# A change to a kernel

A Trainium2 kernel in Tile for eight cores. Each change is traced through the code before it is run; then its result is given, and at the end why.

## The inputs

From the reference program:

~~~python
kernel_name = 'mk_prb_d1_jaxref_r8_554655'
~~~

The reference program's inputs, by name, type and shape, before any split over the cores:

~~~text
L0_attn_hidden_states: bfloat16 [4, 512, 256]
L0_attn_Wi: bfloat16 [256, 256]
L0_attn_Wf: bfloat16 [256, 256]
L0_attn_Wg: bfloat16 [256, 256]
L0_attn_Wo: bfloat16 [256, 256]
L0_attn_gnorm_w: bfloat16 [256]
L0_ffn_w_router: bfloat16 [256, 128]
L0_ffn_w_gate: bfloat16 [256, 1024]
L0_ffn_w_up: bfloat16 [256, 1024]
L0_ffn_w_down: bfloat16 [128, 256]
L0_ffn_amplitudes: bfloat16 [128, 8, 2]
L0_ffn_expert_scale: bfloat16 [128]
L0_ffn_shared_w_gate: bfloat16 [256, 256]
L0_ffn_shared_w_up: bfloat16 [256, 256]
L0_ffn_shared_w_down: bfloat16 [256, 256]
~~~

## The kernel

This version passes the check below.

~~~python
from concourse import mybir, bass
from concourse.masks import make_identity
from concourse.replica_groups import logical_to_physical_core_id, get_dma_mask_from_physical, CoreAddress
F32 = mybir.dt.float32
BF = mybir.dt.bfloat16
ACT = mybir.ActivationFunctionType
OP = mybir.AluOpType
ET = mybir.EngineType
MARK = -float(2 ** 100)
def input_shard_spec():
    return {"L0_attn_hidden_states": (("core_a", "core_b"), "hbm", None)}
def route(arm, frm, to):
    base = arm.logical - arm.logical % 8
    src = logical_to_physical_core_id(base + frm, arm.node_id_4)
    dst = logical_to_physical_core_id(base + to, arm.node_id_4)
    a = CoreAddress.from_physical(dst)
    return a.pnc, a.rid, get_dma_mask_from_physical(src, dst)
def kernel(tc, ins, outs):
    nc = tc.nc
    x_d = ins["L0_attn_hidden_states"]
    out = outs[0]
    H, E, K, I = 256, 128, 8, 128
    V, A, P, G = nc.vector, nc.scalar, nc.tensor, nc.gpsimd
    with (
        tc.sbuf_pool(name="sb", bufs=1) as sb,
        tc.psum_pool(name="pm", bufs=1) as pm,
        tc.manual_schedule(engines={ET.PE, ET.DVE, ET.Activation, ET.Pool, ET.SP}),
    ):
        def T(name, shape, dt=BF):
            return sb.tile(shape, dt, name=name)
        def PS(bank, shape, dt=F32):
            return pm.tile(shape, dt, name="mm", offset=bank * 2048)
        carry = T("carry", [128, 2])
        every = [T(f"every{j}", [128, 8, H]) for j in range(2)]
        x = T("x", [128, 2, H])
        wr = T("wr", [128, 2, E])
        wf = T("wf", [128, 2, H])
        wi = T("wi", [128, 2, H])
        wg = T("wg", [128, 2, H])
        wo = T("wo", [128, 2, H])
        gn = T("gn", [128, 2])
        amp = T("amp", [128, K, 2])
        esc = T("esc", [128, 1])
        wgate = T("wgate", [128, 2, K * I])
        wup = T("wup", [128, 2, K * I])
        wdn = T("wdn", [128, H])
        sg = T("sg", [128, 2, 2 * I])
        su = T("su", [128, 2, 2 * I])
        sd = T("sd", [128, 2, H])
        def kp(ap):
            return ap.rearrange("(c p) n -> p c n", p=128)
        for j in range(2):
            nc.sync.dma_start(out=x[:, j, :], in_=x_d[0, j * 128:(j + 1) * 128, :])
        nc.sync.dma_start(out=wr[:], in_=kp(ins["L0_ffn_w_router"][:, :]))
        nc.sync.dma_start(out=wf[:], in_=kp(ins["L0_attn_Wf"][:, :]))
        nc.sync.dma_start(out=wi[:], in_=kp(ins["L0_attn_Wi"][:, :]))
        nc.sync.dma_start(out=wg[:], in_=kp(ins["L0_attn_Wg"][:, :]))
        nc.sync.dma_start(out=wo[:], in_=kp(ins["L0_attn_Wo"][:, :]))
        for n in range(2):
            s = slice(n * 512, (n + 1) * 512)
            nc.sync.dma_start(out=wgate[:, :, s], in_=kp(ins["L0_ffn_w_gate"][:, s]))
            nc.sync.dma_start(out=wup[:, :, s], in_=kp(ins["L0_ffn_w_up"][:, s]))
            if n == 0:
                nc.sync.dma_start(out=esc[:], in_=ins["L0_ffn_expert_scale"][:].rearrange("(p o) -> p o", o=1))
        nc.sync.dma_start(out=sg[:], in_=kp(ins["L0_ffn_shared_w_gate"][:, :]))
        nc.sync.dma_start(out=su[:], in_=kp(ins["L0_ffn_shared_w_up"][:, :]))
        nc.sync.dma_start(out=sd[:], in_=kp(ins["L0_ffn_shared_w_down"][:, :]))
        nc.sync.dma_start(out=wdn[:], in_=ins["L0_ffn_w_down"][:, :])
        ident = T("ident", [128, 128])
        ones = T("ones", [128, 128])
        mhalf = T("mhalf", [128, 2], F32)
        warm = T("warm", [128, 1], F32)
        zc = T("zc", [128, 2, E + 4], F32)
        o = T("o", [128, 2, 256])
        V.memset(ones[:], 1.0)
        epsc = T("epsc", [128, 1], F32)
        V.memset(epsc[:], 1e-5)
        V.memset(warm[:], 0.0)
        V.memset(mhalf[:], -0.5)
        V.memset(zc[:, :, E:], 3.0e38)
        V.memset(o[:, :, 255:256], 0.0)
        make_identity(nc, ident[:])
        A.activation(out=warm[:], in_=warm[:], func=ACT.Exp)
        spid = nc.partition_id([ET.SP, ET.Activation])
        wps = PS(0, [128, 128])
        def dummy(n):
            for _ in range(n):
                P.matmul(wps[:], lhsT=ones[:], rhs=ones[:], start=True, stop=True)
        dummy(18)
        with tc.collective(
            replica_groups=[list(range(8))],
            shared_outs=[carry[:], every[0][:, 1:8, :], every[1][:, 1:8, :]],
            sems=10,
        ) as cc:
            G.dma_start(out=gn[:], in_=ins["L0_attn_gnorm_w"][:].rearrange("(c p) -> p c", p=128))
            G.dma_start(out=amp[:], in_=ins["L0_ffn_amplitudes"][:, :, :])
            pid = V.partition_id()
            par = pid % 2
            st = T("st", [128, 2, 6], F32)
            mv = T("mv", [128, 2, 2], F32)
            vare = T("vare", [128, 2], F32)
            rstd = T("rstd", [128, 2], F32)
            negm = T("negm", [128, 2], F32)
            xn = T("xn", [128, 2, H])
            xT = T("xT", [128, 2, 256])
            xnT = T("xnT", [128, 2, 256])
            sbc = T("sbc", [128, E], F32)
            rep = T("rep", [128, 2, E + 4], F32)
            top = T("top", [128, 2, 8], F32)
            zs = T("zs", [128, 2], F32)
            ws = T("ws", [128, 2], F32)
            ex = T("ex", [128, 2, E], F32)
            wsel = T("wsel", [128, 2, E])
            den = T("den", [128, 2], F32)
            rden = T("rden", [128, 2], F32)
            V.bn_stats(out=st[:, 0, :], in_=x[:, 0, :])
            V.bn_aggr(out=mv[:, 0, :], in_=st[:, 0, :])
            V.bn_stats(out=st[:, 1, :], in_=x[:, 1, :])
            V.tensor_scalar(out=vare[:, 0:1], in0=mv[:, 0, 1:2], scalar1=1e-5, scalar2=None, op0=OP.add)
            V.bn_aggr(out=mv[:, 1, :], in_=st[:, 1, :])
            V.tensor_scalar(out=negm[:, 0:1], in0=mv[:, 0, 0:1], scalar1=-1.0, scalar2=None, op0=OP.mult)
            V.tensor_scalar(out=vare[:, 1:2], in0=mv[:, 1, 1:2], scalar1=1e-5, scalar2=None, op0=OP.add)
            V.tensor_scalar(out=negm[:, 1:2], in0=mv[:, 1, 0:1], scalar1=-1.0, scalar2=None, op0=OP.mult)
            for j in range(2):
                G.tensor_tensor(out=rstd[:, j:j + 1], in0=vare[:, j:j + 1], in1=mhalf[:, 0:1], op=OP.pow)
            gnf = T("gnf", [128, 2], F32)
            G.tensor_scalar(out=gnf[:], in0=gn[:], scalar1=-0.25, scalar2=1.0, op0=OP.mult, op1=OP.mult)
            def wtrans(w, nm, bank):
                wT = T(nm, [128, 2, H])
                p = PS(bank, [128, 2, H], BF)
                for c in range(2):
                    for r in range(2):
                        P.transpose(p[:, c, r * 128:(r + 1) * 128], w[:, r, c * 128:(c + 1) * 128], ident[:])
                return wT, p
            def xn_tile(j, bank):
                p = PS(bank, [128, 2, 128], BF)
                V.tensor_scalar(out=xn[:, j, :], in0=x[:, j, :], scalar1=negm[:, j:j + 1], scalar2=rstd[:, j:j + 1], op0=OP.add, op1=OP.mult)
                for c in range(2):
                    P.transpose(p[:, c, :], xn[:, j, c * 128:(c + 1) * 128], ident[:])
                return p
            xtp = [PS(1 + k, [128, 2, 128], BF) for k in range(2)]
            for j in range(2):
                for c in range(2):
                    P.transpose(xtp[j][:, c, :], x[:, j, c * 128:(c + 1) * 128], ident[:])
                A.copy(out=xT[:, :, j * 128:(j + 1) * 128], in_=xtp[j][:])
            dummy(2)
            sp = PS(3, [128, E])
            for c in range(2):
                P.matmul(sp[:], lhsT=ones[:], rhs=wr[:, c, :], start=c == 0, stop=c == 1)
            A.copy(out=sbc[:], in_=sp[:])
            zp = PS(4, [128, 2, E])
            for j in range(2):
                for c in range(2):
                    P.matmul(zp[:, j, :], lhsT=xT[:, c, j * 128:(j + 1) * 128], rhs=wr[:, c, :], start=c == 0, stop=c == 1)
            wfT, wfp = wtrans(wf, "wfT", 5)
            A.copy(out=wfT[:], in_=wfp[:])
            xnp0 = xn_tile(0, 6)
            V.scalar_tensor_tensor(out=zc[:, 0, 0:E], in0=sbc[:], scalar=negm[:, 0:1], in1=zp[:, 0, :], op0=OP.mult, op1=OP.add)
            wiT, wip = wtrans(wi, "wiT", 7)
            A.copy(out=wiT[:], in_=wip[:])
            xnp1 = xn_tile(1, 1)
            V.tensor_copy(out=xnT[:, :, 0:128], in_=xnp0[:])
            V.scalar_tensor_tensor(out=zc[:, 1, 0:E], in0=sbc[:], scalar=negm[:, 1:2], in1=zp[:, 1, :], op0=OP.mult, op1=OP.add)
            V.tensor_copy(out=xnT[:, :, 128:256], in_=xnp1[:])
            wgT, wgp = wtrans(wg, "wgT", 2)
            A.copy(out=wgT[:], in_=wgp[:])
            woT, wop = wtrans(wo, "woT", 3)
            for j in range(2):
                V.max(out=top[:, j, :], in_=zc[:, j, :])
            arg = T("arg", [128, 2, E], F32)
            for j in range(2):
                V.tensor_scalar(out=arg[:, j, :], in0=zc[:, j, 0:E], scalar1=top[:, j, 4:5], scalar2=rstd[:, j:j + 1], op0=OP.subtract, op1=OP.mult)
            for j in range(2):
                V.match_replace(out=rep[:, j, :], in_to_replace=top[:, j, :], in_values=zc[:, j, :], imm_value=MARK)
            def scale_wo():
                for c in range(2):
                    V.tensor_scalar(out=woT[:, c, :], in0=wop[:, c, :], scalar1=gnf[:, c:c + 1], scalar2=None, op0=OP.mult)
            tt = [T(f"tt{m}", [128, 2, 256], F32) for m in range(2)]
            gt = T("gt", [128, 2, 256], F32)
            si = T("si", [128, 2, 256], F32)
            nv = T("nv", [128, 2, 256], F32)
            o2 = T("o2", [128, 2, 256])
            ut = T("ut", [128, 2, 256])
            sgg = T("sgg", [128, 2, 256])
            def proj_half(p, q, wT, m):
                for c in range(2):
                    P.matmul(p[:, q, :], lhsT=wT[:, c, m * 128:(m + 1) * 128], rhs=xnT[:, c, :], start=c == 0, stop=c == 1)
            fi = [PS(4 + k, [128, 2, 256]) for k in range(2)]
            for m in range(2):
                proj_half(fi[m], 0, wfT, m)
                proj_half(fi[m], 1, wiT, m)
            sq = T("sq", [128, K, 2], F32)
            pp = T("pp", [128, K], F32)
            ps4 = T("ps4", [128, 4], F32)
            ps2 = T("ps2", [128, 2], F32)
            ps1 = T("ps1", [128, 1], F32)
            pr = T("pr", [128, 1], F32)
            mixf = T("mixf", [128, K], F32)
            mix = T("mix", [128, K])
            G.tensor_tensor(out=sq[:], in0=amp[:], in1=amp[:], op=OP.mult)
            G.tensor_tensor(out=pp[:], in0=sq[:, :, 0], in1=sq[:, :, 1], op=OP.add)
            G.tensor_tensor(out=ps4[:], in0=pp[:, 0:4], in1=pp[:, 4:8], op=OP.add)
            G.tensor_tensor(out=ps2[:], in0=ps4[:, 0:2], in1=ps4[:, 2:4], op=OP.add)
            G.tensor_tensor(out=ps1[:], in0=ps2[:, 0:1], in1=ps2[:, 1:2], op=OP.add)
            G.tensor_scalar(out=ps1[:], in0=ps1[:], scalar1=1e-8, scalar2=1.0, op0=OP.add, op1=OP.mult)
            def gates_si(m):
                V.scalar_tensor_tensor(out=si[:, m, :], in0=tt[m][:, 1, :], scalar=1.0, in1=fi[m][:, 1, :], op0=OP.add, op1=OP.mult)
            def gates_nv(m):
                V.scalar_tensor_tensor(out=nv[:, m, :], in0=tt[m][:, 0, :], scalar=1.0, in1=si[:, m, :], op0=OP.subtract, op1=OP.mult)
            for m in range(2):
                A.activation(out=tt[m][:], in_=fi[m][:], func=ACT.Tanh, scale=0.5)
                G.tensor_scalar(out=gt[:, m, :], in0=tt[m][:, 0, :], scalar1=0.5, scalar2=0.5, op0=OP.mult, op1=OP.add)
            for j in range(2):
                A.activation(out=ex[:, j, :], in_=arg[:, j, :], func=ACT.Exp, accum_out=zs[:, j:j + 1])
            A.activation(out=warm[:], in_=warm[:], func=ACT.Silu)
            gates_si(0)
            V.reciprocal(out=pr[:], in_=ps1[:])
            gates_nv(0)
            G.tensor_tensor(out=mixf[:], in0=pp[:], in1=esc[:].to_broadcast([128, K]), op=OP.mult)
            G.tensor_scalar(out=mix[:], in0=mixf[:], scalar1=pr[:, 0:1], scalar2=1.0, op0=OP.mult, op1=OP.mult)
            for j in range(2):
                V.scalar_tensor_tensor(out=wsel[:, j, :], in0=rep[:, j, 0:E], scalar=MARK, in1=ex[:, j, :], op0=OP.is_equal, op1=OP.mult, accum_out=ws[:, j:j + 1])
            gates_si(1)
            V.scalar_tensor_tensor(out=den[:], in0=zs[:], scalar=1e-8, in1=ws[:], op0=OP.mult, op1=OP.add)
            gates_nv(1)
            V.reciprocal(out=rden[:], in_=den[:])
            def gate_up(j, n, bg, bu):
                tj = slice(j * 128, (j + 1) * 128)
                s = slice(n * 512, (n + 1) * 512)
                g, u = PS(bg, [128, 512]), PS(bu, [128, 512])
                for c in range(2):
                    P.matmul(g[:], lhsT=xnT[:, c, tj], rhs=wgate[:, c, s], start=c == 0, stop=c == 1)
                for c in range(2):
                    P.matmul(u[:], lhsT=xnT[:, c, tj], rhs=wup[:, c, s], start=c == 0, stop=c == 1)
                return g, u
            def mm_gu(p, w, j, n):
                for c in range(2):
                    P.matmul(p[:], lhsT=xnT[:, c, j * 128:(j + 1) * 128], rhs=w[:, c, n * 512:(n + 1) * 512], start=c == 0, stop=c == 1)
            def act(nm, g):
                sgt = T("sgt" + nm, [128, 512])
                A.activation(out=sgt[:], in_=g[:], func=ACT.Silu)
                return sgt
            def mul(nm, sgt, u):
                bas = T("bas" + nm, [128, 4, 128])
                V.tensor_tensor(out=bas[:].rearrange("p a b -> p (a b)"), in0=sgt[:], in1=u[:], op=OP.mult)
                return bas
            def mul_c(nm, sgt, u, j):
                bas = T("bas" + nm, [128, 4, 128])
                for k in range(4):
                    V.scalar_tensor_tensor(out=bas[:, k, :], in0=u[:, k * 128:(k + 1) * 128], scalar=cj[:, j, 4 + k:5 + k],
                                           in1=sgt[:, k * 128:(k + 1) * 128], op0=OP.mult, op1=OP.mult)
                return bas
            tjs = [slice(j * 128, (j + 1) * 128) for j in range(2)]
            rs = T("rs", [128, 2], F32)
            rse = T("rse", [128, 2], F32)
            mT = T("mT", [128, 2, 128])
            shg = T("shg", [128, 2, 256])
            hT = T("hT", [128, 2, 256])
            apx = T("apx", [128, 2, H], F32)
            ub1 = T("ub1", [128, 512])
            wselT = T("wselT", [128, 2, 128])
            cj = T("cj", [128, 2, K], F32)
            diag = {}
            def mk_diag(j, n):
                diag[j, n] = T(f"diag{j}{n}", [128, 4, 128])
                G.affine_select(out=diag[j, n][:], in_=cj[:, j, n * 4:n * 4 + 4].unsqueeze(2).to_broadcast([128, 4, 128]),
                                compare_op=OP.is_equal, fill=0.0, base=0, pattern=[[0, 4], [-1, 128]], channel_multiplier=1)
            g00, u00 = gate_up(0, 0, 0, 1)
            gp = PS(2, [128, 2, 256])
            for m in range(2):
                proj_half(gp, m, wgT, m)
            g01, u01 = PS(6, [128, 512]), PS(7, [128, 512])
            mm_gu(g01, wgate, 0, 1)
            wtp = PS(4, [128, 2, 128], BF)
            for j in range(2):
                P.transpose(wtp[:, j, :], wsel[:, j, :], ident[:])
            V.tensor_copy(out=wselT[:], in_=wtp[:])
            mm_gu(u01, wup, 0, 1)
            g10, u10 = PS(5, [128, 512]), PS(4, [128, 512])
            mm_gu(g10, wgate, 1, 0)
            cp = PS(4, [128, 2, K])
            for j in range(2):
                P.matmul(cp[:, j, :], lhsT=wselT[:, j, :], rhs=mix[:], start=True, stop=True)
            def get_cj():
                V.tensor_tensor(out=cj[:], in0=cp[:], in1=rden[:].unsqueeze(2).to_broadcast([128, 2, K]), op=OP.mult)
            with tc.If(par == 0) as even:
                for m in range(2):
                    V.tensor_tensor_scan(out=o[:, m, :], data0=gt[:, m, :], data1=nv[:, m, :], initial=0.0, op0=OP.mult, op1=OP.add)
                    if m == 0:
                        get_cj()
            with even.Else():
                scale_wo()
                get_cj()
            for arm in tc.SwitchCoreId([ET.Pool], n=128):
                r = arm.logical % 8
                if r % 2 == 0:
                    pnc, rid, mask = route(arm, r, r + 1)
                    for m in range(2):
                        cc.remote_dma(carry[:, m:m + 1], o[:, m, 255:256], remote_sem=cc.sems[m], pid=pnc, routing_id=rid, dma_engine_mask=mask)
                else:
                    for m in range(2):
                        cc.wait_inc(cc.sems[m], bin(route(arm, r - 1, r)[2]).count("1"), acquire=[carry[:, m:m + 1]])
            for j, n in ((0, 0), (0, 1), (1, 0), (1, 1)):
                mk_diag(j, n)
            sgt00 = act("00", g00)
            sgt01 = act("01", g01)
            bas00 = mul("00", sgt00, u00)
            A.activation(out=sgg[:], in_=gp[:], func=ACT.Silu)
            sgt10 = act("10", g10)
            g11, u11 = PS(0, [128, 512]), PS(1, [128, 512])
            hg, hu = PS(6, [128, 2, 256]), PS(2, [128, 2, 256])
            mm_gu(g11, wgate, 1, 1)
            for m in range(2):
                proj_half(hg, m, sg, m)
            mm_gu(u11, wup, 1, 1)
            mm_gu(u10, wup, 1, 0)
            A.activation(out=shg[:], in_=hg[:], func=ACT.Silu)
            init = T("init", [128, 2], F32)
            with tc.If(par == 1) as odd:
                for m in range(2):
                    V.tensor_copy(out=init[:, m:m + 1], in_=carry[:, m:m + 1])
                    V.tensor_tensor_scan(out=o[:, m, :], data0=gt[:, m, :], data1=nv[:, m, :], initial=init[:, m:m + 1], op0=OP.mult, op1=OP.add)
            with odd.Else():
                scale_wo()
            for c in range(2):
                A.activation(out=o2[:, c, :], in_=o[:, c, :], func=ACT.Square)
            for m in range(2):
                proj_half(hu, m, su, m)
            bas01 = mul("01", sgt01, u01)
            mps = [PS(3, [128, 128]), PS(1, [128, 128])]
            fs = [PS(5, [128, H]), PS(7, [128, H])]
            rp = PS(6, [128, 2])
            aps = [None, None]
            def combo(j, n, b):
                for k in range(4):
                    P.matmul(mps[j][:], lhsT=b[:, k, :], rhs=diag[j, n][:, k, :], start=(n == 0 and k == 0), stop=(n == 1 and k == 3))
            def p_ap(j):
                for c in range(2):
                    P.matmul(aps[j][:], lhsT=ut[:, c, tjs[j]], rhs=woT[:, c, :], start=c == 0, stop=c == 1)
            def p_sd(j, last):
                for c in range(2):
                    P.matmul(fs[j][:], lhsT=hT[:, c, tjs[j]], rhs=sd[:, c, :], start=False, stop=last and c == 1)
            def h_mul(j):
                V.tensor_tensor(out=hT[:, :, tjs[j]], in0=shg[:, :, tjs[j]], in1=hu[:, :, tjs[j]], op=OP.mult)
            P.matmul(fs[0][:], lhsT=ident[:], rhs=x[:, 0, :], start=True, stop=False)
            for j in range(2):
                for c in range(2):
                    P.matmul(rp[:, j:j + 1], lhsT=o2[:, c, tjs[j]], rhs=ones[:, 0:1], start=c == 0, stop=c == 1)
            A.copy(out=ub1[:], in_=u11[:])
            A.activation(out=rse[:], in_=rp[:], func=ACT.Identity, scale=0.0625 / H, bias=epsc[:])
            sgt11 = act("11", g11)
            def p_ut(j):
                G.tensor_tensor(out=ut[:, :, tjs[j]], in0=o[:, :, tjs[j]], in1=sgg[:, :, tjs[j]], op=OP.mult)
            p_ut(0)
            G.tensor_tensor(out=rs[:, 0:1], in0=rse[:, 0:1], in1=mhalf[:, 0:1], op=OP.pow)
            p_ut(1)
            G.tensor_tensor(out=rs[:, 1:2], in0=rse[:, 1:2], in1=mhalf[:, 0:1], op=OP.pow)
            combo(0, 0, bas00)
            combo(0, 1, bas01)
            aps[0] = PS(6, [128, H])
            p_ap(0)
            h_mul(0)
            A.copy(out=mT[:, 0, :], in_=mps[0][:])
            p_sd(0, False)
            P.matmul(fs[0][:], lhsT=mT[:, 0, :], rhs=wdn[:], start=False, stop=True)
            A.activation(out=apx[:, 0, :], in_=aps[0][:], func=ACT.Copy, scale=rs[:, 0:1])
            bas10 = mul("10", sgt10, u10)
            bas11 = mul("11", sgt11, ub1)
            h_mul(1)
            fins = [every[j][:, 0, :] for j in range(2)]
            V.tensor_tensor(out=fins[0], in0=apx[:, 0, :], in1=fs[0][:], op=OP.add)
            combo(1, 0, bas10)
            combo(1, 1, bas11)
            aps[1] = PS(0, [128, H])
            p_ap(1)
            P.matmul(fs[1][:], lhsT=ident[:], rhs=x[:, 1, :], start=True, stop=False)
            p_sd(1, False)
            A.copy(out=mT[:, 1, :], in_=mps[1][:])
            A.activation(out=apx[:, 1, :], in_=aps[1][:], func=ACT.Copy, scale=rs[:, 1:2])
            P.matmul(fs[1][:], lhsT=mT[:, 1, :], rhs=wdn[:], start=False, stop=True)
            V.tensor_tensor(out=fins[1], in0=apx[:, 1, :], in1=fs[1][:], op=OP.add)
            def tot(arm, ranks):
                return sum(bin(route(arm, q, 0)[2]).count("1") for q in ranks)
            pieces = ((0, (0,), 'S'), (0, (1,), 'S'), (0, (2, 4), 'A'), (0, (3, 5), 'S'), (1, (0, 1), 'A'), (0, (6, 7), 'S'), (1, (2, 4, 6), 'A'), (1, (3, 5, 7), 'S'))
            for arm in tc.SwitchCoreId([ET.Pool], n=128):
                r = arm.logical % 8
                if r:
                    for j in range(2):
                        g = [p[0] == j and r in p[1] for p in pieces].index(True)
                        pnc, rid, mask = route(arm, r, 0)
                        cc.remote_dma(every[j][:, r, :], fins[j], remote_sem=cc.sems[2 + g], pid=pnc, routing_id=rid, dma_engine_mask=mask)
                else:
                    for g, (j, q, _) in enumerate(pieces):
                        far = [p for p in q if p]
                        if far:
                            cc.wait_inc(cc.sems[2 + g], tot(arm, far), acquire=[every[j][:, p, :] for p in far])
        o_v = out[:, :, :].flatten().rearrange("(r j p h) -> j p r h", j=2, p=128, h=H)
        with tc.If(spid == 0):
            for j, q, e in pieces:
                s = slice(q[0], q[-1] + 1, q[1] - q[0] if len(q) > 1 else 1)
                eng = nc.scalar if e == "A" else nc.sync
                eng.dma_start(out=o_v[j, :, s, :], in_=every[j][:, s, :])
~~~

## The check

Each version is built for the chip and then run in the instruction-level simulator with its race detector on. The run must end, and the outputs must be finite and agree with the reference within bounds. A version can fail by a data race, a semaphore race, a deadlock, NaN or inf, wrong values, a read of memory that it has not written, or a refusal by the build. The simulator fills memory that was never written with NaN and refuses most reads of bytes that still belong to an earlier tile. Tile gives a tile its slot at its first write; tiles of one tag take their slots in the order in which the code first writes them, while other ready work may be reordered; a deadlock over slots is found when the kernel is built. The race detector takes semaphore waits and drains, with what follows from them, as order. Queue order serves between TensorE's matmuls and transposes, except in the row-tile case below; on another engine it does not order a compute instruction's write after an earlier compute instruction's read, whatever the distance. It also counts as data races, when nothing orders them, two engines on one PSUM bank and 32-partition quadrant, reads included; two matmuls from different row tiles of one tiling mode into one bank and quadrant; and two Pool instructions in which different Q7 cores both read or both write the same 16 partitions, the cores being counted from each operand's start partition. A wait on an engine's compute instruction covers its earlier compute instructions. Most reads of SBUF or PSUM bytes last written under another tensor's name are refused, padding included.

## Change 1, to the kernel above

~~~diff
--- before.py
+++ after.py
@@ -291,16 +291,18 @@
             with even.Else():
                 scale_wo()
                 get_cj()
-            for arm in tc.SwitchCoreId([ET.Pool], n=128):
-                r = arm.logical % 8
-                if r % 2 == 0:
-                    pnc, rid, mask = route(arm, r, r + 1)
-                    for m in range(2):
+            def send_carry(m):
+                for arm in tc.SwitchCoreId([ET.Pool], n=128):
+                    r = arm.logical % 8
+                    if r % 2 == 0:
+                        pnc, rid, mask = route(arm, r, r + 1)
                         cc.remote_dma(carry[:, m:m + 1], o[:, m, 255:256], remote_sem=cc.sems[m], pid=pnc, routing_id=rid, dma_engine_mask=mask)
-                else:
-                    for m in range(2):
+                    else:
                         cc.wait_inc(cc.sems[m], bin(route(arm, r - 1, r)[2]).count("1"), acquire=[carry[:, m:m + 1]])
-            for j, n in ((0, 0), (0, 1), (1, 0), (1, 1)):
+            send_carry(0)
+            mk_diag(0, 0)
+            send_carry(1)
+            for j, n in ((0, 1), (1, 0), (1, 1)):
                 mk_diag(j, n)
             sgt00 = act("00", g00)
             sgt01 = act("01", g01)
~~~

### Trace

1. The diff, hunk by hunk.
 - The single `for arm in tc.SwitchCoreId([ET.Pool], n=128)` that held two carry transfers becomes `send_carry(m)`, one switch per `m`. It touches `carry[:, m:m + 1]`, `o[:, m, 255:256]`, `cc.sems[0]` and `cc.sems[1]`.
 - `send_carry(0)`, `mk_diag(0, 0)`, `send_carry(1)` now follow in that order. This touches `cj[:, 0, 0:4]` and `diag00`.
 - The remaining loop makes `(0, 1), (1, 0), (1, 1)`, so `(0, 0)` drops out of it. No PSUM bank, tag or shape alters.

2. Are four diagonals still made, each once? The direct call makes `(0,0)` and the loop makes the other three. `combo(0,0,..)`, `combo(0,1,..)`, `combo(1,0,..)` and `combo(1,1,..)` read those four keys. The dictionary is filled before `combo` is first called, and each tile has its own name, so no slot is shared. The count closes.

3. Semaphore values, by hand.
 - On rank 0, `send_carry(0)` takes the even arm and issues one DMA to rank 1 with `remote_sem=cc.sems[0]`. `send_carry(1)` issues one with `cc.sems[1]`.
 - On rank 1, the waits are on `cc.sems[0]` and then `cc.sems[1]`, each by the bit count of `route(arm, 0, 1)[2]`. The sender computes its mask with `route(arm, 0, 1)` as well.
 - Middle pair: rank 4 sends to 5, and rank 5 counts `route(arm, 4, 5)`. Last pair: rank 6 sends to 7, and rank 7 counts `route(arm, 6, 7)`.
 - Each semaphore receives one transfer on an odd rank and is waited on once. Can increments of transfer 1 satisfy the wait for transfer 0? No, the indices differ. The final gather uses `cc.sems[2 + g]` with g from 1 to 7, so it reaches indices 3 to 9 of the ten and does not overlap 0 and 1.

4. Does `send_carry` bind the right values? `m` is its parameter, and `arm` and `r` are assigned afresh inside it. Its body is traced at the call, so no late closure matters. `route`, `cc`, `carry` and `o` exist before the first call. The later final switch assigns its own `arm` and `r`. Nothing outside reads a stale `r` or `mask`.

5. Who writes the source of the first send? On an even core `V.tensor_tensor_scan(out=o[:, 0, :], ...)` writes column 255, and the send reads `o[:, 0, 255:256]`. The scan is in `tc.If(par == 0)`, traced before the switch. Tile tracks the read after write and generates the semaphore. The second send reads `o[:, 1, 255:256]`, written by the second scan in the same block. If the dependence is met only at the end of the `If`, the first send is merely later. On an odd core the Pool takes the wait arm, and the early `V.memset(o[:, :, 255:256], 0.0)` still gives the traced read a writer. No unwritten bytes are sent.

6. Does an odd core's later scan overwrite `o` while a send reads it? The odd scan runs under `par == 1`, where no carry send is issued. An even core skips that scan and executes `scale_wo()`, which writes `woT`. The source of each even send stays unchanged afterwards. Moving the second send behind one diagonal opens no overwrite.

7. Is `cj` ready for the moved `mk_diag(0, 0)`? Even branch: scan for m=0, then `get_cj()`, then scan for m=1. Odd branch: `scale_wo()`, then `get_cj()`. Both write all of `cj` before the switch in trace order, and the Pool read carries the dependence on DVE. Neither branch leaves `cj` unwritten. `get_cj` reads `cp` in PSUM on DVE, while the Pool reads only `cj` in SBUF, so the rule in the Trainium skill's "PSUM — Partial Sum Buffer" that GpSimd cannot access PSUM is kept.

8. Can the new Pool position make a cycle? Even core: the first send needs the m=0 scan, `mk_diag(0,0)` needs `cj`, and the second send needs the m=1 scan. These are all in one earlier DVE block. Its inputs are `gt`, `nv`, `cp` and `rden`. The Pool writes of `gt` and of `mix`, which feeds `cp`, stand earlier on the Pool queue. None of them waits on `diag00`.
 Odd core: the Pool waits for carry 0, then makes `diag00`, then waits for carry 1. `cj` comes from the first conditional's `Else`, before the DVE reaches `V.tensor_copy(out=init[:, m:m + 1], in_=carry[:, m:m + 1])`. So `diag00` does not need that copy. Even ranks need no carry from odd ranks before sending carry. The graph has no return edge here.

9. Could the second carry be read early on an odd core? `acquire=[carry[:, m:m + 1]]` sits on the wait of the same `m`, and the DVE copy for that column depends on it. The `m=0` copy needs only column 0 and the `m=1` copy needs column 1. Columns are 2 bytes each and disjoint. The remote write of column 1 may land while column 0 is read, with no shared byte.
 Could that write land before the Pool reaches its second wait? It may, since the diagonal stands in between. The semaphore then already holds the count, and no instruction between the two waits clears it or reads column 1.

10. Do the Pool instruction and the DMAs race? `mk_diag` reads `cj` and writes `diag00`. The sends read `o` and write remote `carry`. The byte ranges are disjoint, whether or not the DMAs have completed. The "GPSIMD Engine Reference" of the Trainium skill warns that consecutive Pool instructions do not synchronise the Q7 cores. Here the operands start at partition 0, so each core keeps its own sixteen partitions, and no later diagonal reads `diag00`.

11. Is the additional switch legal? It has the same `ET.Pool` and `n=128` as the final one, and its arms hold either one `remote_dma` or one `wait_inc`, forms already used separately. `mk_diag` stands outside both switches, so every core executes it. The expansion of the switch and the remote-readiness mechanism are not printed, and the Trainium skill does not say how they are built; no printed line ties them to a fixed switch count. This remains the residual doubt.

12. Later Pool work: `p_ut` and both `pow` operations still follow all diagonals and both carry switches. TensorE's `combo` reads depend on the diagonal tiles themselves, so the earlier `diag00` neither removes nor replaces a wait. SBUF allocation is unchanged, as the same tiles are requested.

13. Weighing: no definite fault appears. The riskiest new access is the read of `cj` between the two carry transfers. `get_cj()` in both branches of the preceding conditional closes it, and separate `cc.sems[m]` close the split transfer. The forecast is a pass, with doubt only over unseen handling of the additional switch.

Verdict before the run: it passes the check (chance of passing: 88 in 100).

### Result

The version passed the check.

## Why change 1 passed

A near version failed with a data race:

~~~text
concourse.bass_interp.WorkerRaceCondition: Worker process crashed during simulation: 4 (exit code 1), 6 (exit code 1)
Worker 4 raised bass_rust.RaceCondition: Multi-core race on carry_102: prior op issued by core 2, current op issued by core 2 (detected on core 3)
WRITE(carry_102) without proper synchronization with prior op WRITE(carry_102) that updates collective_0_88 to 16, but this WRITE only waited on collective_0_88 >= 0.
[cut]
~~~

From that version to this one:

~~~diff
--- before.py
+++ after.py
@@ -305,29 +305,4 @@
             for j, n in ((0, 1), (1, 0), (1, 1)):
                 mk_diag(j, n)
-            mm_gu(u01, wup, 0, 1)
-            g10, u10 = PS(5, [128, 512]), PS(4, [128, 512])
-            mm_gu(g10, wgate, 1, 0)
-            cp = PS(4, [128, 2, K])
-            for j in range(2):
-                P.matmul(cp[:, j, :], lhsT=wselT[:, j, :], rhs=mix[:], start=True, stop=True)
-            def get_cj():
-                V.tensor_tensor(out=cj[:], in0=cp[:], in1=rden[:].unsqueeze(2).to_broadcast([128, 2, K]), op=OP.mult)
-            with tc.If(par == 0) as even:
-                for m in range(2):
-                    V.tensor_tensor_scan(out=o[:, m, :], data0=gt[:, m, :], data1=nv[:, m, :], initial=0.0, op0=OP.mult, op1=OP.add)
-                    if m == 0:
-                        get_cj()
-            with even.Else():
-                scale_wo()
-                get_cj()
-            for arm in tc.SwitchCoreId([ET.Pool], n=128):
-                r = arm.logical % 8
-                if r % 2 == 0:
-                    pnc, rid, mask = route(arm, r, r + 1)
-                    for m in range(2):
-                        cc.remote_dma(carry[:, m:m + 1], o[:, m, 255:256], remote_sem=cc.sems[m], pid=pnc, routing_id=rid, dma_engine_mask=mask)
-                else:
-                    for m in range(2):
-                        cc.wait_inc(cc.sems[m], bin(route(arm, r - 1, r)[2]).count("1"), acquire=[carry[:, m:m + 1]])
             sgt00 = act("00", g00)
             sgt01 = act("01", g01)
~~~

The easiest place to break was the carry transfer: splitting one switch into two calls must leave each `carry[:, m:m + 1]` written once, under its own semaphore. `send_carry(0)` and `send_carry(1)` do that: even rank r sends column m once to r + 1 on `cc.sems[m]`, and the receiver declares `bin(route(arm, r - 1, r)[2]).count("1")` for the same pair. The odd core's `init` copy and scan come later and are held by `acquire=[carry[:, m:m + 1]]`. By settled fact a default `cc.wait_inc` executes nothing on Pool, so on an odd core `mk_diag(0, 0)` sits behind no wait for a carry; its input is `cj`, which `get_cj()` writes in both branches before the switches.

The near version kept, after the diagonals, the old block with its own loop of `cc.remote_dma(carry[:, m:m + 1], ...)`, so each column was sent a second time. The message names two writes of `carry_102`, both by core 2 and detected on core 3: the later one waited only for `collective_0_88 >= 0`, while the prior one raises it to 16. Nothing orders the second send behind the first one's landing. Sending once removes that pair. The deciding rule, that two remote writes to the same bytes from separate `cc.remote_dma` calls, as here, need an order, rests on the message, which does not name the column that raced.

The trace in hindsight. Step 3 decided it, with step 7 for the moved diagonal. Step 8 is false at "the Pool waits for carry 0, then makes `diag00`, then waits for carry 1": a default `cc.wait_inc` only declares the coming count, and Pool is not held. Step 9's "before the Pool reaches its second wait" has the same fault; the true guard is the later DVE read of the acquired column. Neither changes the finding: for step 8 the absence of those two Pool waits only removes edges from the graph, and for step 9 the DVE read of the acquired column is still guarded. Step 11 rested on the unprinted expansion of the switch; the pass settles that doubt for the check, not for the chip.

To carry over. When a carry send is split into several calls, check that every destination column is still sent exactly once on its own semaphore, and that no copy of the old send block remains.
